# A change to a kernel

A Trainium2 kernel in raw Bass. Each change is traced through the code before it is run; then its result is given, and at the end why.

## The inputs

From the reference program:

~~~python
kernel_name = 'mk_vit_tower_d1_tok_img512_r4_b1c55b'
~~~

The reference program's inputs, by name, type and shape:

~~~text
x: float32 [64, 3, 224, 224]
L0_tok_W: float32 [128, 2352]
L0_tok_b: float32 [128]
L0_tok_class_token: float32 [1, 128]
L0_tok_pos_embed: float32 [65, 128]
L0_attn_Wx: float32 [512, 128]
L0_attn_bx: float32 [512]
L0_attn_Wfx: float32 [512, 128]
L0_attn_bfx: float32 [512]
L0_attn_Wslice: float32 [32, 64]
L0_attn_bslice: float32 [32]
L0_attn_Wq: float32 [64, 64]
L0_attn_Wk: float32 [64, 64]
L0_attn_Wv: float32 [64, 64]
L0_attn_Wout: float32 [128, 512]
L0_attn_bout: float32 [128]
L0_attn_temperature: float32 [1, 8, 1, 1]
L0_ffn_Wq: float32 [128, 128]
L0_ffn_bq: float32 [128]
L0_ffn_Wk: float32 [128, 128]
L0_ffn_bk: float32 [128]
L0_ffn_Wv: float32 [128, 128]
L0_ffn_bv: float32 [128]
L0_ffn_Wo: float32 [128, 128]
L0_ffn_bo: float32 [128]
L0_ffn_g1: float32 [128]
L0_ffn_beta1: float32 [128]
L0_ffn_g2: float32 [128]
L0_ffn_beta2: float32 [128]
L0_ffn_Wg: float32 [128, 8]
L0_ffn_bg: float32 [8]
L0_ffn_W1: float32 [8, 128, 512]
L0_ffn_b1: float32 [8, 512]
L0_ffn_W2: float32 [8, 512, 128]
L0_ffn_b2: float32 [8, 128]
~~~

## The kernel

This version passes the check below. Parts that the changes do not touch are left out, as marked.

~~~python
import concourse.bass as bass
from concourse import mybir
from contextlib import ExitStack
def vit_tower_kernel(nc, x, tok_w, tok_b, tok_cls, tok_pos,
                     wx, bx, wfx, bfx, wslice, bslice, wq, wk, wv, wout, bout, temp,
                     f_wq, f_bq, f_wk, f_bk, f_wv, f_bv, f_wo, f_bo, g1, beta1, g2, beta2,
                     wg, bg, w1, b1, w2, b2, out):
    fp32 = mybir.dt.float32
    int32 = mybir.dt.int32
    uint32 = mybir.dt.uint32
    ALU = mybir.AluOpType
    ACT = mybir.ActivationFunctionType
    AX = mybir.AxisListType.X
    B, C, IMG, _ = x.shape
    D = tok_w.shape[0]
    S = tok_pos.shape[0]
    NP = 8
    PS = IMG // NP
    NPP = NP * NP
    GI = 4
    G = B // GI
    R = GI * S
    H, M = temp.shape[1], wslice.shape[0]
    DH = wslice.shape[1]
    HH = H // 4
    Q = GI * HH
    DH2 = D // H
    E, _, HID = w1.shape
    HC = HID // D
    TAIL = PS // (C + 1)
    STEPS = PS - TAIL
    assert C == 3 and STEPS == C * TAIL and 4 * M == 128 and D == 128
    T128 = 128
    NT = (B * S) // T128 + E
    EPS = 1e-5
    UNITS = 2 * GI
    UH = H // 2
    UW = UH * S
    VW = DH2 + 1
    T_SLOT = [2, 2, 2, 3, 3, 3, 3, 3]
    T_FIRST = [0, 1, 1, 2, 2, 2, 1, 3]
# ... lines 42 to 44 left out
    LAST = G + 7
    RW = D + 4
    REG = -(-(B * S) // T128) * T128 + T128
    NONE = E * REG
    BLANK = 2 * E * T128
    ctx = ExitStack()
    with ctx:
        def sb(name, shape, dt=fp32):
            return ctx.enter_context(nc.sbuf_tensor(name, shape, dt))
        def ps(name, cols=512):
            return ctx.enter_context(nc.psum_tensor(name, [128, cols], fp32))
        def sem(name):
            return ctx.enter_context(nc.semaphore(name))
        xs_dram = nc.dram_tensor("rows_by_expert", (E * REG + E * T128, RW), fp32, kind="Internal").ap()
        blank_dram = nc.dram_tensor("blank_rows", (E * T128, RW), fp32, kind="Internal").ap()
        h_dram = nc.dram_tensor("h_rows", (B * S + BLANK, D), fp32, kind="Internal").ap()
        XCOLS = GI * NP * IMG
# ... lines 62 to 71 left out
        hT_all = sb("hT_all", [D, G, R])
        ident = sb("ident", [128, 128])
# ... lines 74 to 80 left out
        w_log = sb("w_log", [D, H * M])
        w_stp = sb("w_stp", [D, H, 2 * DH])
        woutT = sb("woutT", [128, 4, D])
        bout_col = sb("bout_col", [D, 1])
        wq_aug = sb("wq_aug", [D, D])
        wk_aug = sb("wk_aug", [D, D])
        wv_aug = sb("wv_aug", [D, D])
# ... lines 88 to 145 left out
        ps_a2 = ps("ps_a2", 1024)
        ps_a3 = ps("ps_a3")
        ps_f = ps("ps_f")
        ps_s = ps("ps_s")
        ps_e = ps("ps_e")
        s_ld = [sem(f"weights_loaded{k}") for k in range(8)]
# ... lines 152 to 154 left out
        s_dve0 = sem("setup_dve")
        s_pool0 = sem("setup_pool")
        s_pe0 = sem("setup_pe")
# ... lines 158 to 165 left out
        s_hT = sem("tokens_transposed")
        s_hTc = sem("tokens_transposed_kept")
# ... lines 168 to 251 left out
        NTH = -(-(B * S) // T128)
        NR = 4
# ... lines 254 to 261 left out
        NJ = NT // 4 + 1
# ... lines 263 to 305 left out
        s_out = sem("out_stored")
        def tile_bodies(eng, body, last=NT):
            for k in range(8):
                body(k, k // 4, k % 4)
            with eng.Fori(2, last // 4, 1) as j:
                for q in range(4):
                    body(j * 4 + q, j, q)
            for k in range(last // 4 * 4, NT + 4):
                body(k, k // 4, k % 4)
        def tile(k, lag):
            return 0 <= k - lag < NT if isinstance(k, int) else True
        def entry(t, k):
            return t[0:1, k:k + 1] if isinstance(k, int) else t[0:1, bass.ds(k, 1)]
        PACK = 4
        def tile_experts(eng, table, lag):
            held = {}
            def expert(k, j, q):
                if q == 0:
                    held[0] = eng.value_load(entry(table, j), min_val=0, max_val=E ** PACK - 1)
                if not tile(k, lag):
                    return None
                return (held[0] // E ** q) % E
            return expert
        block = ctx.enter_context(nc.Block())
        def upto(eng, s, per, g, k=None):
            n = g * per + (per if k is None else k)
            if isinstance(g, int) and n <= 0:
                return
            eng.wait_ge(s, n)
        def bodies(eng, body, end=G, start=0):
            for i in range(start, LOOP0):
                body(i, i // 2, i % 2)
            with eng.Fori(LOOP0 // 2, end // 2, 1) as j:
                for p in range(2):
                    body(j * 2 + p, j, p)
            for i in range(end, LAST):
                body(i, i // 2, i % 2)
        def part(t, g, n):
            return t[:, g * n:(g + 1) * n] if isinstance(g, int) else t[:, bass.ds(g * n, n)]
        def on(i, lag):
            return 0 <= i - lag < G if isinstance(i, int) else True
        DVE0 = {}
        n = 0
        for name in ("pad_zero", "wpad", "aug1", "aug2", "aug3", "wx1", "wx2", "wfx1", "wfx2", "wslT", "idA",
                     "pos", "cls", "itemp", "wlog", "wstp", "wout", "wvo", "negk", "wqa", "wqs", "wka", "wva"):
            n += 1
            DVE0[name] = n
        PE0 = {name: k + 1 for k, name in enumerate(("wslT", "A", "pos", "wlog", "wstp", "wout", "wvo"))}
        TB = (STEPS + 3) // 4
        wtok_nat = xbuf[1][:, 0:C * PS * PS]
        assert C * PS * PS == tok_w.shape[1]
        wpad = xbuf[1][:, C * PS * PS:C * PS * PS + STEPS * 128]
        hT_cols = hT_all[:, :, :].rearrange("p g r -> p (g r)")
        blank = [hT_cols[:, c0:c0 + E * RW].rearrange("p (e n) -> p e n", e=E) for c0 in (7 * R, 7 * R + E * RW)]
        wx_nat = x_all[0:DH, 3 * H:4 * H, :]
        wfx_nat = x_all[0:DH, 0:H, :]
        wout_nat = hT_all[:, 0:2, 0:256].rearrange("p a n -> p a n")
        wq_nat = x_all[0:DH, H, 0:DH]
        wk_nat = x_all[0:DH, H, DH:2 * DH]
        wv2 = kT[:, 0, 0:2 * DH]
        wout_raw = km[:, :, :, :].rearrange("p a h n -> p (a h n)")[:, 0:4 * D]
        wsl_nat = x_all[0:M, H + 2, 0:DH]
        wslT = x_all[0:DH, H + 3, 0:M]
# ... lines 369 to 375 left out
        itemp = hT_all[:, 3, H:2 * H]
        cls_col = hT_all[:, 3, 2 * H:2 * H + 1]
        neg_keep = hT_all[:, 3, 2 * H + 1:2 * H + 2]
        lastq = hT_all[:, 4, 0:D]
        lastk = hT_all[:, 5, 0:D]
        lastv = hT_all[:, 6, 0:D]
        natq = hT_all[:, 4, D:2 * D]
        natk = hT_all[:, 5, D:2 * D]
        natv = hT_all[:, 6, D:2 * D]
        def row(a, n=128):
            return a.rearrange("(o n) -> o n", o=1).broadcast_to([n, a.shape[0]])
        def image_of(p, b):
            return xbuf[p][:, b * NP * IMG:(b + 1) * NP * IMG]
        def load_pixels(eng, g, p, zeroed=None):
            if not isinstance(g, int) or g >= 2:
                upto(eng, s_tok, 1, g - 2)
            for b in range(GI):
                if zeroed is not None:
                    eng.wait_ge(*zeroed[b])
                for c in range(C):
                    src = x[bass.ds(g * GI + b, 1), c, :, :].rearrange("o h w -> (o h) w") if not isinstance(g, int) \
                        else x[g * GI + b, c, :, :]
                    dst = image_of(p, b)[32 * c:32 * c + PS, :].rearrange("p (a w) -> p a w", a=NP)
                    eng.dma_start(dst, src.rearrange("(a y) w -> y a w", y=PS)).then_inc(s_x[p], 16)
        def blank_rows(eng, experts):
            eng.wait_ge(s_padi, 1)
            for e in experts:
                first = eng.value_load(entry(pad_i, e), min_val=0, max_val=NONE)
                eng.dma_start(xs_dram[bass.ds(first, T128), :], blank_dram[e * T128:(e + 1) * T128, :]).then_inc(s_pads, 16)
        def sp_tail(sp):
# ... lines 406 to 410 left out
            def load(k, j, q):
                first = sp.value_load(entry(tr_i, k), min_val=0, max_val=NONE + (E - 1) * T128)
                upto(sp, s_xtP, 1, k - NR)
                upto(sp, s_xb, 1, k - NR)
                sp.dma_start(xt[:, q, :], xs_dram[bass.ds(first, T128), :]).then_inc(s_xt[q], 16)
            for k in range(3):
                load(k, 0, k)
            def body(k, j, q):
                if not isinstance(k, int) or k + 3 < NT:
                    load(k + 3, j, (q + 3) % NR)
# ... lines 421 to 425 left out
        def pool_pause(n):
            upto(nc.gpsimd, s_pause, 1, n - 1)
            nc.gpsimd.tensor_tensor(pool_pause_out[:, :], ones[0:1, 0:1], ones[0:1, 0:1], ALU.add).then_inc(s_pause, 1)
        def pool_tail(pool):
            for p in range(2):
                pool.wait_ge(s_hst[p], 16 * (G // 2))
            pool.wait_ge(s_pads, 16 * (E + 4))
            def body(k, j, q):
                if tile(k, 4):
                    upto(pool, s_z, 1, k - 4)
                    upto(pool, s_ix, 1, k - 4)
                    pool_pause(G + k - 4)
                    pool.indirect_dma_start(h_dram, bass.IndirectOffsetOnAxis(ap=idx[:, q:q + 1], axis=0),
                                            zb[:, q, :], None, compute_op=ALU.add).then_inc(s_zadd[q], 16)
                if tile(k, 3):
                    t, a = k - 3, (q + 1) % 2
                    upto(pool, s_mc, 3, t)
                    nc.gpsimd.tensor_tensor(rs_m[:, a:a + 1], ve_m[:, a:a + 1], mhalf[:, 0:1], ALU.pow).then_inc(s_mr, 1)
            tile_bodies(pool, body)
        def pe_tail(pe):
            pe.wait_ge(s_moew, 64)
            upto(pe, s_base, 1, G - 1)
            nc.tensor.transpose(ps_a1[:, 0:E * HC], b1_nat, ident[0:E * HC, 0:E * HC]).then_inc(s_b1p, 1)
            pe.wait_ge(s_pk, 1)
            expert = tile_experts(pe, pk_w2, 2)
            ps_x = (ps_s, ps_e)
            ps_y = (ps_a3, ps_f)
            def body(k, j, q):
                a, o_ = q % 2, (q + 1) % 2
                ed = expert(k, j, q)
                if tile(k, 1):
                    upto(pe, s_xtT, 1, k - 1)
                    upto(pe, s_w1c, 1, k - 1)
                    upto(pe, s_gl, 1, k - 3)
                    for c in range(HC):
                        c0 = o_ * HID + c * 128
                        mm = nc.tensor.matmul(ps_a2[:, c0:c0 + 128], w1c[:, o_, c * 128:(c + 1) * 128], xtT[:, o_, :],
                                              start=True, stop=True)
                    mm.then_inc(s_w1, 1)
                if tile(k, 0):
                    pe.wait_ge(s_xt[q], (j + 1) * 16)
                    upto(pe, s_xtT, 1, k - 2)
                    nc.tensor.transpose(ps_x[a][:, 0:D], xt[:, q, 0:D], ident[:, :]).then_inc(s_xtP, 1)
                if tile(k, 2):
                    upto(pe, s_gl, 1, k - 2)
                    upto(pe, s_rz, 1, k - 4)
                    for c in range(HC):
                        mm = nc.tensor.matmul(ps_y[a][:, 0:D], hbT[:, a, c, :],
                                              w2_sb[:, bass.ds(ed, 1), c, :].rearrange("p o n -> p (o n)"),
                                              start=(c == 0), stop=(c == HC - 1))
                    mm.then_inc(s_w2, 1)
            tile_bodies(pe, body)
        def act_tail(act):
            blank_rows(act, range(4, E))
            act.preload_act_table(ACT.Gelu)
            ps_x = (ps_s, ps_e)
            def body(k, j, q):
                a, o_ = q % 2, (q + 1) % 2
                if tile(k, 0):
                    upto(act, s_xtP, 1, k)
                    upto(act, s_w1, 1, k - 2)
                    nc.scalar.activation(xtT[:, a, :], ps_x[a][:, 0:D], ACT.Copy).then_inc(s_xtT, 1)
                if tile(k, 1):
                    upto(act, s_w1, 1, k - 1)
                    upto(act, s_w2, 1, k - 3)
                    for c in range(HC):
                        c0 = o_ * HID + c * 128
                        g = nc.scalar.activation(hbT[:, o_, c, :], ps_a2[:, c0:c0 + 128], ACT.Gelu,
                                                 bias=w1c[:, o_, HID + c:HID + c + 1])
                    g.then_inc(s_gl, 1)
            tile_bodies(act, body)
        RC = {name: k + 1 for k, name in enumerate((
            "pad", "cnt", "cmp", "nt", "ntc", "step", "le", "te", "lew", "row", "row2", "tef", "pk1", "pk1s", "pk2", "pk2s", "pki"))}
        def dve_tail(dve):
            v = nc.vector
            done = [0]
            def step(ins, name):
                done[0] += 1
                assert RC[name] == done[0], name
                ins.then_inc(s_rc, 1)
                dve.wait_ge(s_rc, done[0])
# ... lines 507 to 514 left out
            step(v.tensor_scalar(step_e[:, :], nt[:, :], -float(T128), float(REG), ALU.mult, ALU.add), "step")
# ... lines 516 to 535 left out
            ps_y = (ps_a3, ps_f)
            def body(k, j, q):
                a, o_ = q % 2, (q + 1) % 2
                ea = expert(k, j, q)
                z = tile(k, 4)
                if tile(k, 0):
                    upto(dve, s_w1, 1, k - 2)
                    upto(dve, s_gl, 1, k - 2)
                    upto(dve, s_w1c, 1, k - 1)
                    v.memset(pause[:, 1:2], 0.0)
                    v.tensor_copy(w1c[:, a, :], w1_sb[:, bass.ds(ea, 1), :].rearrange("p o n -> p (o n)")).then_inc(s_w1c, 1)
                if tile(k, 3):
                    t, d = k - 3, (q + 1) % NR
                    if not isinstance(k, int) or t >= NR:
                        dve.wait_ge(s_zadd[d], 16 * (t // NR if isinstance(k, int) else (j if q == 3 else j - 1)))
                    upto(dve, s_w2, 1, t)
                    upto(dve, s_xb, 1, t)
                    v.tensor_tensor(zb[:, d, :], xb[:, d, :], ps_y[o_][:, 0:D], ALU.add).then_inc(s_rz, 1)
                    v.tensor_copy(idx[:, d:d + 1], idf[:, d:d + 1]).then_inc(s_ix, 1)
                if tile(k, 0):
                    dve.wait_ge(s_xt[q], (j + 1) * 16)
                    v.tensor_copy(idf[:, q:q + 1], xt[:, q, D:D + 1])
                    v.tensor_tensor(xb[:, q, :], xt[:, q, 0:D], b2_bc[:, bass.ds(ea, 1), :].rearrange("p o n -> p (o n)"),
                                    ALU.add).then_inc(s_xb, 1)
                if tile(k, 3):
                    upto(dve, s_rz, 1, t)
                    v.bn_stats(st_m[:, :], zb[:, d, :]).then_inc(s_mc, 1)
                if z:
                    v.scalar_tensor_tensor(zb[:, q, :], zb[:, q, :], mv_m[:, a, 0:1], g2_bc[:, :], ALU.subtract, ALU.mult)\
                        .then_inc(s_mn, 1)
                if tile(k, 3):
                    upto(dve, s_mc, 3, t, 1)
                    v.memset(pause[:, 0:1], 0.0)
                    v.bn_aggr(mv_m[:, o_, :], st_m[:, :]).then_inc(s_mc, 1)
                if z:
                    upto(dve, s_mr, 1, k - 4)
                    upto(dve, s_mn, 1, k - 4)
                    v.scalar_tensor_tensor(zb[:, q, :], zb[:, q, :], rs_m[:, a:a + 1], beta2_bc[:, :], ALU.mult, ALU.add)\
                        .then_inc(s_z, 1)
                if tile(k, 3):
                    upto(dve, s_mc, 3, t, 2)
                    v.tensor_scalar(ve_m[:, o_:o_ + 1], mv_m[:, o_, 1:2], EPS, None, ALU.add).then_inc(s_mc, 1)
            tile_bodies(dve, body)
        @block.sync
        def _(sp):
            sp.dma_start(wtok_nat, tok_w).then_inc(s_ld[0], 16)
            sp.dma_start(pos_nat, tok_pos).then_inc(s_ld[1], 16)
            sp.dma_start(cls_col, tok_cls.rearrange("o n -> n o")).then_inc(s_ld[1], 16)
            sp.dma_start(b_tok[:, :], tok_b.rearrange("(n o) -> n o", o=1)).then_inc(s_ld[1], 16)
            load_pixels(sp, 0, 0, ((s_xzd, 1), (s_xzd, 2), (s_xz, 1), (s_xz, 2)))
            for nat, last, wd, bd_ in ((natq, lastq, f_wq, f_bq), (natk, lastk, f_wk, f_bk), (natv, lastv, f_wv, f_bv)):
                sp.dma_start(nat[0:D - 1, :], wd[0:D - 1, :]).then_inc(s_ld[5], 16)
                sp.dma_start(nat[D - 1:D, :], row(bd_, 1)).then_inc(s_ld[5], 16)
                sp.dma_start(last, wd[D - 1:D, :].broadcast_to([D, D])).then_inc(s_ld[5], 16)
            sp.dma_start(wo_sb[:, :], f_wo).then_inc(s_ld[6], 16)
            sp.dma_start(wg_sb[:, :], wg).then_inc(s_ld[6], 16)
            sp.dma_start(bo_bc[:, :], row(f_bo, S)).then_inc(s_ld[7], 16)
            sp.dma_start(g1_bc[:, :], row(g1, S)).then_inc(s_ld[7], 16)
            sp.dma_start(beta1_bc[:, :], row(beta1, S)).then_inc(s_ld[7], 16)
            sp.dma_start(bg_bc[:, :], row(bg, S)).then_inc(s_ld[7], 16)
            sp.dma_start(g2_bc[:, :], row(g2)).then_inc(s_ld[7], 16)
            sp.dma_start(beta2_bc[:, :], row(beta2)).then_inc(s_ld[7], 16)
            sp.wait_ge(s_padt, 5)
            for k, dst in enumerate((blank_dram, xs_dram[NONE:NONE + E * T128, :])):
                first = B * S + k * E * T128
                sp.dma_start(dst.rearrange("(e p) n -> p e n", p=T128), blank[k]).then_inc(s_pads, 16)
                sp.dma_start(h_dram[first:first + E * T128, :].rearrange("(e p) n -> p e n", p=T128), blank[k][:, :, 0:D])\
                  .then_inc(s_pads, 16)
            load_pixels(sp, 1, 1, tuple((s_xz, 3 + b) for b in range(GI)))
            def body(i, j, p):
                if on(i, 0) and (not isinstance(i, int) or i + 2 < G):
                    load_pixels(sp, i + 2, p)
                if on(i, 3):
                    g = i - 3
                    upto(sp, s_h2, 1, g)
                    dst = h_dram[bass.ds(g * R, R), :] if not isinstance(g, int) else h_dram[g * R:(g + 1) * R, :]
                    sp.dma_start(dst.rearrange("(b s) d -> s b d", s=S), h2[:, 1 - p, :, :]).then_inc(s_hst[1 - p], 16)
            bodies(sp, body, G - 2)
            upto(sp, s_tok, 1, G - 1)
            sp.dma_start(w1_sb[:, :, 0:HID], w1.rearrange("e c n -> c e n")).then_inc(s_moew, 16)
            sp.dma_start(w2_sb, w2.rearrange("e (c p) n -> p e c n", p=D)).then_inc(s_moew, 16)
            sp.dma_start(b1_nat, b1.rearrange("e (c n) -> (e c) n", c=HC)).then_inc(s_moew, 16)
            sp.dma_start(b2_bc, b2.rearrange("(o e) n -> o e n", o=1).broadcast_to([128, E, D])).then_inc(s_moew, 16)
            sp_tail(sp)
        @block.gpsimd
        def _(pool):
            nc.gpsimd.memset(ident[:, :], 0.0).then_inc(s_pool0, 1)
            pool.wait_ge(s_pool0, 1)
            nc.gpsimd.affine_select(out=ident[:, :], in_=ident[:, :], compare_op=ALU.not_equal, fill=1.0,
# ... lines 625 to 668 left out
            def rstd(name, s_chain, s_r, g):
                _, _, ve, rs = lnb[name]
                upto(pool, s_chain, 3, g)
                nc.gpsimd.tensor_tensor(rs[0:S, :], ve[0:S, :], mhalf[0:S, :], ALU.pow).then_inc(s_r, 1)
            def masked_k(g, u, p):
                b, hf = u // 2, u % 2
                upto(pool, s_s2p, UNITS, g, u - 1)
                kv = kT[:, p, b * S:(b + 1) * S].unsqueeze(1).broadcast_to([D, UH, S])
                mv = head_mask[:, hf * UH:(hf + 1) * UH].unsqueeze(2).broadcast_to([D, UH, S])
                nc.gpsimd.tensor_tensor(km[:, u % 2, :, :], kv, mv, ALU.mult).then_inc(s_km, 1)
            def body(i, j, p):
                g1, f1, f2, f3, f4 = i - 1, i - 4, i - 5, i - 6, i - 7
                A1, F1, F2, F3, F4 = (on(i, k) for k in (1, 4, 5, 6, 7))
                def masks(*units):
                    if F2:
                        for u in units:
                            masked_k(f2, u, 1 - p)
                if F2:
                    upto(pool, s_k, 1, f2)
                masks(0, 1)
                if F1:
                    rstd("f1", s_f1c, s_f1r, f1)
                if F3:
                    upto(pool, s_x2, 1, f3)
                    upto(pool, s_t, 1, f3 - 1)
                    nc.gpsimd.tensor_tensor(xr[:, :, :], part(x_all, f3, GI), bo_bc[:, :].unsqueeze(1).broadcast_to([S, GI, D]),
                                            ALU.add).then_inc(s_xr, 1)
                masks(2, 3)
                if A1:
                    rstd("a1", s_a1c, s_a1r, g1)
                masks(4)
                if F3:
                    rstd("f3", s_f3c, s_f3r, f3)
                masks(5)
                if F3:
                    upto(pool, s_tn, 1, f3)
                    nc.gpsimd.tensor_tensor(xr[:, :, :], xr[:, :, :], g1_bc[:, :].unsqueeze(1).broadcast_to([S, GI, D]),
                                            ALU.mult).then_inc(s_tg, 1)
                    upto(pool, s_tg, 1, f3)
                    upto(pool, s_tTp, 1, f3 - 2)
                    if not isinstance(f3, int) or f3 >= 2:
                        pool.wait_ge(s_scat[p], 16 * GI * ((f3 - 2) // 2 + 1 if isinstance(f3, int) else j - 3))
                    nc.gpsimd.tensor_tensor(ts[:, p, :, 0:D], xr[:, :, :], beta1_bc[:, :].unsqueeze(1).broadcast_to([S, GI, D]),
                                            ALU.add).then_inc(s_t, 1)
                masks(6, 7)
                if A1:
                    weights(g1, 0)
                if F4:
                    upto(pool, s_t, 1, f4)
                    upto(pool, s_id, 1, f4)
                    upto(pool, s_pos, 1, f4)
                    pool_pause(f4)
                    for b in range(GI):
                        pool.indirect_dma_start(xs_dram, bass.IndirectOffsetOnAxis(ap=pos_i[:, 1 - p, b:b + 1], axis=0),
                                                ts[:, 1 - p, b, :], None).then_inc(s_scat[1 - p], 16)
                if A1:
                    weights(g1, 1)
            def weights(g1, r):
                wv_ = w[:, 2 * r:2 * r + 2, :].rearrange("p b (h m) -> p (b h) m", m=M)
                upto(pool, s_wc, 2, g1, r + 1)
                nc.gpsimd.tensor_tensor(wv_, wv_, mx1[:, 2 * r * H:(2 * r + 2) * H].unsqueeze(2).broadcast_to([S, 2 * H, M]),
                                        ALU.mult).then_inc(s_w, 1)
            bodies(pool, body)
            pool_tail(pool)
        @block.tensor
        def _(pe):
            pe.wait_ge(s_pool0, 8)
            pe.wait_ge(s_dve0, DVE0["wpad"])
            wp = wpad.rearrange("p (s n) -> p s n", s=STEPS)
            for k in range(TB):
                if k >= 2:
                    pe.wait_ge(s_wt, k - 1)
                for q in range(4 * k, min(4 * k + 4, STEPS)):
                    last = nc.tensor.transpose(ps_a2[:, (q % 8) * 128:(q % 8) * 128 + 128], wp[:, q, :], ident[:, :])
                last.then_inc(s_pe0, 1)
            pe.wait_ge(s_ld[3], 64)
            nc.tensor.transpose(ps_a1[0:DH, 0:M], wsl_nat, ident[0:M, 0:M]).then_inc(s_pe0, 1)
            nc.tensor.matmul(ps_a1[0:DH, 128:128 + DH], wq_nat, wk_nat, start=True, stop=True).then_inc(s_pe0, 1)
            pe.wait_ge(s_ld[1], 48)
            nc.tensor.transpose(ps_a1[:, 192:192 + S], pos_nat, ident[0:S, 0:S]).then_inc(s_pe0, 1)
            def patch_products(i, p, slot, half):
                g = i
# ... lines 751 to 762 left out
            def scores(g, u, pq):
                b = u // 2
                upto(pe, s_km, UNITS, g, u + 1)
                if u == 0:
                    upto(pe, s_q, 1, g)
                upto(pe, s_s2, UNITS, g, u)
                nc.tensor.matmul(ps_s[0:S, 0:UW], qT[:, pq, b * S:(b + 1) * S],
                                 km[:, u % 2, :, :].rearrange("p h s -> p (h s)"), start=True, stop=True)\
                    .then_inc(s_s2p, 1)
            def exp_transposes(g, u):
                upto(pe, s_e2, UNITS, g, u + 1)
                upto(pe, s_eT, UNITS, g, u)
                upto(pe, s_cx, UNITS, g, u)
                for h in range(UH):
                    mm = nc.tensor.transpose(ps_e[0:S, h * S:(h + 1) * S], e2[:, u % 2, h * S:(h + 1) * S], ident[0:S, 0:S])
                mm.then_inc(s_eTp, 1)
            def contexts(g, u, pq):
                b, hf = u // 2, u % 2
                upto(pe, s_eT, UNITS, g, u + 1)
                if u == 0:
                    upto(pe, s_v2, 1, g)
                c0 = 300 + (u % 2) * UH * VW
                for h in range(UH):
                    hd = hf * UH + h
                    mm = nc.tensor.matmul(ps_e[0:S, c0 + h * VW:c0 + (h + 1) * VW], eT[:, u % 2, h * S:(h + 1) * S],
                                          va[:, pq, b, hd * VW:(hd + 1) * VW], start=True, stop=True)
                mm.then_inc(s_cp, 1)
            def token_outputs(g, jc, pw):
                hh, jj = jc // 2, jc % 2
                if jc == 0:
                    upto(pe, s_osb, 2, g)
                    upto(pe, s_wT, 1, g)
                    upto(pe, s_h2, 1, g - 1)
                upto(pe, s_ox, 4, g, jc)
                for b in range(GI):
                    mm = nc.tensor.matmul(ps_a3[:, b * S:(b + 1) * S], osb[:, b * HH + hh, jj * 128:(jj + 1) * 128],
                                          wT[:, pw, b * HH + hh, :], start=True, stop=True)
                mm.then_inc(s_oxp, 1)
            def body(i, j, p):
                g1, g2, g3, f1, f2, f3, f4 = (i - k for k in range(1, 8))
                T, A1, A2, A3, F1, F2, F3, F4 = (on(i, k) for k in range(8))
                for slot in range(8):
# ... lines 805 to 822 left out
                    if slot == 4:
# ... lines 824 to 829 left out
                        if F1:
                            upto(pe, s_q, 1, f1)
                            nc.tensor.matmul(ps_f[:, 0:R], wk_aug[:, :], xaT[:, :], start=True, stop=True).then_inc(s_kp, 1)
                    if T:
                        patch_products(i, p, slot, 0)
# ... lines 835 to 881 left out
                    if slot == 3:
# ... lines 883 to 894 left out
                        if F1:
                            upto(pe, s_xaT, 1, f1)
                            upto(pe, s_r3, 1, f3)
                            nc.tensor.matmul(ps_f[:, 0:R], wq_aug[:, :], xaT[:, :], start=True, stop=True).then_inc(s_qp, 1)
                    if slot == 4:
                        if A1:
# ... lines 901 to 975 left out
                    if T and 0 < slot < 6:
                        patch_products(i, p, slot, 1)
            pe.wait_ge(s_wt, TB)
            body(0, 0, 0)
            pe.wait_ge(s_dve0, DVE0["wslT"])
            nc.tensor.matmul(ps_f[:, 0:H * M], e_last, bsl_row.rearrange("p a n -> p (a n)"), start=True, stop=False)
            for h in range(H):
                last = nc.tensor.matmul(ps_f[:, h * M:(h + 1) * M], wx_nat[:, h, :], wslT, start=False, stop=(h == H - 1))
            last.then_inc(s_pe0, 1)
            pe.wait_ge(s_dve0, DVE0["idA"])
            for h in range(H):
                last = nc.tensor.matmul(ps_a2[:, h * 128:(h + 1) * 128], wfx_nat[:, h, :], idA, start=True, stop=True)
            last.then_inc(s_pe0, 1)
            pe.wait_ge(s_ld[4], 48)
            wo4 = wout_nat.rearrange("p a (c n) -> p a c n", c=2)
            for k in range(4):
                last = nc.tensor.transpose(ps_a3[:, k * 128:(k + 1) * 128], wo4[:, k // 2, k % 2, :], ident[:, :])
            last.then_inc(s_pe0, 1)
            pe.wait_ge(s_dve0, DVE0["wout"])
            pe.wait_ge(s_ldv, 32)
            nc.tensor.matmul(ps_a3[:, :], wv2, wout_raw, start=True, stop=True).then_inc(s_pe0, 1)
            pe.wait_ge(s_dve0, DVE0["wva"])
            pe.wait_ge(s_ld[6], 32)
            bodies(pe, body, start=1)
            pe_tail(pe)
        @block.scalar
        def _(act):
            act.dma_start(wx_nat, wx.rearrange("(h d) c -> d h c", d=DH)).then_inc(s_ld[2], 16)
            act.dma_start(wfx_nat, wfx.rearrange("(h d) c -> d h c", d=DH)).then_inc(s_ld[2], 16)
            act.dma_start(bx_nat, bx.rearrange("(h d) -> d h", d=DH), allow_slow_non_contiguous=True).then_inc(s_ld[2], 16)
            act.dma_start(bfx_nat, bfx.rearrange("(h d) -> d h", d=DH), allow_slow_non_contiguous=True).then_inc(s_ld[2], 16)
            act.dma_start(wq_nat, wq).then_inc(s_ld[3], 16)
            act.dma_start(wk_nat, wk).then_inc(s_ld[3], 16)
            act.dma_start(wsl_nat, wslice).then_inc(s_ld[3], 16)
            act.wait_ge(s_wv2, 1)
            for k in range(2):
                act.dma_start(wv2[k * DH:(k + 1) * DH, k * DH:(k + 1) * DH], wv).then_inc(s_ldv, 16)
            act.dma_start(bsl_row.rearrange("p a (h m) -> p (a h) m", m=M),
                         bslice.rearrange("(o n) -> o n", o=1).unsqueeze(1).broadcast_to([1, H, M]))\
              .then_inc(s_ld[3], 16)
            act.dma_start(wout_nat, wout.rearrange("p (a n) -> p a n", a=2)).then_inc(s_ld[4], 16)
            act.dma_start(bout_col[:, :], bout.rearrange("(n o) -> n o", o=1)).then_inc(s_ld[4], 16)
            act.dma_start(temp_bc, row(temp.rearrange("a h b c -> (a h b c)"))).then_inc(s_ld[4], 16)
            act.preload_act_table(ACT.Exp)
            def pixel_tail(n, p, c):
                if c == 0:
                    act.wait_ge(s_x[p], n * 16 * C * GI)
                px = xbuf[p].rearrange("p (a n) -> p a n", n=PS)
                copy(px[96:96 + PS, :, c * TAIL:(c + 1) * TAIL], px[32 * c:32 * c + PS, :, STEPS:PS], s_tail)
            def copy(dst, src, s):
                nc.scalar.activation(dst, src, ACT.Copy).then_inc(s, 1)
            pixel_tail(1, 0, 0)
            def body(i, j, p):
                g1, g2, g3, f1, f2, f3 = (i - k for k in range(1, 7))
                T, A1, A2, A3, F1, F2, F3 = (on(i, k) for k in range(7))
                if isinstance(i, int) and i == 7:
                    act.wait_ge(s_pads, 64)
                for slot in range(8):
                    gc_, uc, C_ = (f3, 7, F3) if slot == 0 else (f2, slot - 1, F2)
                    if C_:
                        upto(act, s_eTp, UNITS, gc_, uc + 1)
                        upto(act, s_cp, UNITS, gc_, uc - 1)
                        copy(eT[:, uc % 2, :], ps_e[0:S, 0:UW], s_eT)
                    if F2:
                        upto(act, s_s2, UNITS, f2, slot + 1)
                        nc.scalar.activation(e2[:, slot % 2, :], e2[:, slot % 2, :], ACT.Exp).then_inc(s_e2, 1)
                    if slot == 0:
                        if A1:
                            upto(act, s_hT, 1, g1)
                            copy(part(hT_all, g1, 1), hT[:, :, :].rearrange("p b s -> p (b s)").unsqueeze(1), s_hTc)
                        if A2:
                            upto(act, s_wTp, 1, g2)
                            upto(act, s_oxp, 4, g2 - 2)
                            copy(wT[:, p, :, :].rearrange("p (a q) s -> p a (q s)", a=2),
# ... lines 1050 to 1081 left out
                    if slot == 4:
# ... lines 1083 to 1086 left out
                        if A3:
                            upto(act, s_oTp, 1, g3)
                            upto(act, s_hp2, 1, g3 - 1)
                            nc.scalar.activation(oT[:, :], ps_a3[:, 0:R], ACT.Identity, bias=bout_col[:, :]).then_inc(s_oT, 1)
                        if A1:
                            upto(act, s_sub1, 2, g1, 1)
# ... lines 1093 to 1115 left out
                    if slot == 6:
                        if A3:
                            upto(act, s_hp2, 1, g3)
                            upto(act, s_x2, 1, g3 - 2)
                            if not isinstance(g3, int) or g3 >= 2:
                                act.wait_ge(s_hst[1 - p], 16 * ((g3 - 2) // 2 + 1 if isinstance(g3, int) else j - 2 + p))
                            copy(h2[:, 1 - p, :, :], ps_a3[0:S, :].rearrange("p (b n) -> p b n", b=GI), s_h2)
                        if F3:
# ... lines 1124 to 1146 left out
        def _(dve):
            v = nc.vector
            n0 = [0]
            def step(ins, name=None):
                n0[0] += 1
                if name is not None:
                    assert DVE0[name] == n0[0], (name, n0[0])
                ins.then_inc(s_dve0, 1)
                dve.wait_ge(s_dve0, n0[0])
            wp = wpad.rearrange("p (s n) -> p s n", s=STEPS)
            step(v.memset(wpad.rearrange("p (s c n) -> p s c n", s=STEPS, c=4)[:, :, :, PS:32], 0.0), "pad_zero")
# ... lines 1158 to 1167 left out
            for k in range(TB):
                dve.wait_ge(s_pe0, k + 1)
                n = min(4, STEPS - 4 * k) * 128
                v.tensor_copy(wt4[:, 512 * k:512 * k + n], ps_a2[:, (k % 2) * 512:(k % 2) * 512 + n]).then_inc(s_wt, 1)
            step(v.memset(xn[:, :, D - 1:D], 1.0), "aug1")
            step(v.memset(xa[:, :, D - 1:D], 1.0), "aug2")
            step(v.memset(va[:, :, :, :].rearrange("p a b n -> p (a b n)"), 1.0), "aug3")
            dve.wait_ge(s_ld[2], 64)
            for nat, bias, n1, n2 in ((wx_nat, bx_nat, "wx1", "wx2"), (wfx_nat, bfx_nat, "wfx1", "wfx2")):
                step(v.tensor_tensor(nat[:, :, 0:D - 1], nat[:, :, 0:D - 1],
                                     nat[:, :, D - 1:D].broadcast_to([DH, H, D - 1]), ALU.subtract), n1)
                step(v.tensor_copy(nat[:, :, D - 1:D], bias.unsqueeze(2)), n2)
            dve.wait_ge(s_pool0, 8)
            v.memset(e_last[:, 0:D - 1], 0.0)
            v.memset(e_last[:, D - 1:D], 1.0)
            dve.wait_ge(s_pe0, TB + PE0["pos"])
            v.tensor_copy(idA[:, 0:DH], ident[0:DH, 0:DH])
            step(v.tensor_copy(wslT, ps_a1[0:DH, 0:M]), "wslT")
            step(v.tensor_scalar(idA[:, DH:2 * DH], ps_a1[0:DH, 128:128 + DH], float(DH) ** -0.5, None, ALU.mult), "idA")
            step(v.tensor_copy(posT[:, :], ps_a1[:, 192:192 + S]), "pos")
            dve.wait_ge(s_ld[1], 48)
            step(v.tensor_scalar(hT[:, :, 0:1], posT[:, 0:1].unsqueeze(1).broadcast_to([D, GI, 1]), cls_col, None, ALU.mult), "cls")
            dve.wait_ge(s_ld[4], 48)
            step(v.reciprocal(itemp, temp_bc), "itemp")
            dve.wait_ge(s_pe0, TB + PE0["wlog"])
            step(v.tensor_tensor(w_log[:, :].rearrange("p (h m) -> p h m", h=H),
                                 ps_f[:, 0:H * M].rearrange("p (h m) -> p h m", h=H),
                                 itemp.unsqueeze(2).broadcast_to([D, H, M]), ALU.mult), "wlog")
            dve.wait_ge(s_pe0, TB + PE0["wstp"])
            step(v.tensor_copy(w_stp[:, :, :].rearrange("p h n -> p (h n)"), ps_a2[:, :]), "wstp")
            dve.wait_ge(s_pe0, TB + PE0["wout"])
            step(v.tensor_copy(wout_raw, ps_a3[:, :]), "wout")
            dve.wait_ge(s_pe0, TB + PE0["wvo"])
            step(v.tensor_copy(woutT[:, :, :].rearrange("p h n -> p (h n)"), ps_a3[:, :]), "wvo")
            dve.wait_ge(s_ld[5], 9 * 16)
            step(v.tensor_scalar(neg_keep, ident[:, D - 1:D], -1.0, None, ALU.add), "negk")
            step(v.scalar_tensor_tensor(wq_aug[:, :], lastq, neg_keep, natq, ALU.mult, ALU.add), "wqa")
            step(v.tensor_scalar(wq_aug[:, :], wq_aug[:, :], float(DH2) ** -0.5, None, ALU.mult), "wqs")
            step(v.scalar_tensor_tensor(wk_aug[:, :], lastk, neg_keep, natk, ALU.mult, ALU.add), "wka")
            step(v.scalar_tensor_tensor(wv_aug[:, :], lastv, neg_keep, natv, ALU.mult, ALU.add), "wva")
            dve.wait_ge(s_gapz, 2)
            v.memset(zeros[:, :], 0.0)
            dve.wait_ge(s_ld[7], 96)
            dve.wait_ge(s_iota, 13)
            def norm_sums(name, src, s_chain, g):
                st = lnb[name][0]
                for b in range(GI):
                    ins = v.bn_stats(st[0:S, b, :], src[:, b, :])
                ins.then_inc(s_chain, 1)
            def norm_moments(name, s_chain, g):
                st, mv, ve, _ = lnb[name]
                upto(dve, s_chain, 3, g, 1)
                v.memset(pause[0:S, 0:1], 0.0)
                for b in range(GI):
                    ins = v.bn_aggr(mv[0:S, b, :], st[0:S, b, :])
                ins.then_inc(s_chain, 1)
                upto(dve, s_chain, 3, g, 2)
                v.tensor_scalar(ve[0:S, :].unsqueeze(2), mv[0:S, :, 1:2], EPS, None, ALU.add).then_inc(s_chain, 1)
            def norm_stats(name, src, s_chain, g):
                norm_sums(name, src, s_chain, g)
                norm_moments(name, s_chain, g)
            def norm_apply(name, dst, src, cols, s_r, s_done, g):
                _, mv, _, rs = lnb[name]
                upto(dve, s_r, 1, g)
                for b in range(GI):
                    ins = v.tensor_scalar(dst(b), src[:, b, 0:cols], mv[0:S, b, 0:1], rs[0:S, b:b + 1],
                                          ALU.subtract, ALU.mult)
                ins.then_inc(s_done, 1)
            def body(i, j, p):
                g1, g2, g3, f1, f2, f3, f4 = (i - k for k in range(1, 8))
                T, A1, A2, A3, F1, F2, F3, F4 = (on(i, k) for k in range(8))
                psh = ps_a1[0:S, :].rearrange("p (b n) -> p b n", b=GI)
                for slot in range(8):
# ... lines 1241 to 1255 left out
                    if slot == 7:
                        if T:
# ... lines 1258 to 1260 left out
                            v.scalar_tensor_tensor(hT[:, :, 1:S], ps_t[:, 0:GI * NPP].rearrange("p (b n) -> p b n", b=GI),
                                                   b_tok[:, :], posT[:, 1:S].unsqueeze(1).broadcast_to([D, GI, NPP]),
                                                   ALU.add, ALU.mult).then_inc(s_hT, 1)
                        if on(i, 3):
                            upto(dve, s_h2, 1, g3)
                            norm_sums("f1", h2[:, 1 - p, :, :], s_f1c, g3)
                    if slot == 0:
# ... lines 1268 to 1273 left out
                        if F4:
# ... lines 1275 to 1280 left out
                            v.tensor_tensor(eqb[:, :, :], eqb[:, :, :], wsc[:, :].unsqueeze(1).broadcast_to([S, GI, E]),
                                            ALU.mult).then_inc(s_oc, 1)
                            upto(dve, s_oc, 4, f4, 3)
                            v.tensor_reduce(rmx[:, 1, :], eqb[:, :, :], AX, ALU.max).then_inc(s_oc, 1)
# ... lines 1285 to 1288 left out
                    if slot == 1:
                        if A2:
                            gp = ps_a2[:, :].rearrange("p (q n) -> p q n", q=Q)
                            upto(dve, s_gp, 1, g2)
                            v.tensor_scalar(rn[:, :].unsqueeze(2), gp[:, :, D - 1:D], EPS, None, ALU.add).then_inc(s_gc, 1)
                            upto(dve, s_gc, 2, g2, 1)
                            v.reciprocal(rn[:, :], rn[:, :]).then_inc(s_gc, 1)
                            upto(dve, s_gc, 2, g2)
                            upto(dve, s_vp, 1, g2 - 1)
                            v.tensor_tensor(gn[:, :, :], gp, rn[:, :].unsqueeze(2).broadcast_to([128, Q, 128]),
                                            ALU.mult).then_inc(s_gn, 1)
                    if slot == 3:
                        if F3:
# ... lines 1302 to 1309 left out
                    if slot == 4:
                        if F4:
# ... lines 1312 to 1317 left out
                            v.tensor_tensor(base[:, :], base[:, :], ps_s[0:S, c1:c1 + E], ALU.add).then_inc(s_base, 1)
                            v.tensor_tensor(rkb[:, :, :], rkb[:, :, :], ohb[:, :, :], ALU.mult).then_inc(s_rkc, 1)
                            upto(dve, s_rkc, 3, f4, 2)
                            v.tensor_reduce(pos_f[:, :], rkb[:, :, :], AX, ALU.add).then_inc(s_rkc, 1)
# ... lines 1322 to 1325 left out
                    if slot == 5:
# ... lines 1327 to 1335 left out
                        if F3:
                            if not isinstance(f3, int) or f3 >= 2:
                                dve.wait_ge(s_scat[p], 16 * GI * ((f3 - 2) // 2 + 1 if isinstance(f3, int) else j - 3))
                            tid = ts[:, p, :, D:D + 1]
                            v.tensor_scalar(tid, tid, float(2 * R), None, ALU.add).then_inc(s_id, 1)
                    if slot == 6 and A2:
                        upto(dve, s_aexp, 1, g2)
# ... lines 1343 to 1346 left out
                        v.tensor_tensor(sc[:, :, :], sc[:, :, :], smx[:, :].unsqueeze(2).broadcast_to([128, Q, M]),
                                        ALU.mult).then_inc(s_ac, 1)
                        upto(dve, s_ac, 4, g2)
                        upto(dve, s_osp, 1, g2 - 1)
# ... lines 1351 to 1353 left out
                    if C_:
                        c0 = 300 + (uc % 2) * UH * VW
                        cv = ps_e[0:S, c0:c0 + UH * VW].rearrange("p (h n) -> p h n", h=UH)
                        upto(dve, s_cp, UNITS, gc_, uc + 1)
                        v.reciprocal(rcx[:, uc % 2, :].unsqueeze(2), cv[:, :, DH2:VW]).then_inc(s_cr, 1)
                        upto(dve, s_cr, UNITS, gc_, uc + 1)
                        if uc == 0:
# ... lines 1361 to 1382 left out
                            upto(dve, s_gtp, 1, f3)
                            v.tensor_tensor(glb[:, :, :], ps_f[0:S, 0:GI * E].rearrange("p (b n) -> p b n", b=GI),
                                            bg_bc[:, :].unsqueeze(1).broadcast_to([S, GI, E]), ALU.add).then_inc(s_gt, 1)
            def weight_sums(g1, r):
                m = mx1[:, 2 * r * H:(2 * r + 2) * H]
                upto(dve, s_exp1, 2, g1, r + 1)
                v.tensor_reduce(m, w[:, 2 * r:2 * r + 2, :].rearrange("p b (h m) -> p (b h) m", m=M), AX, ALU.add).then_inc(s_ws, 1)
                upto(dve, s_ws, 2, g1, r + 1)
                v.reciprocal(m, m).then_inc(s_wc, 1)
            def self_max(dve, v, g1, r):
                lv = ps_a1[0:S, :].rearrange("p (a m) -> p a m", m=M)
                upto(dve, s_lg, 2, g1, r + 1)
                v.tensor_reduce(mx1[:, 2 * r * H:(2 * r + 2) * H], lv, AX, ALU.max).then_inc(s_mx1, 1)
                upto(dve, s_mx1, 2, g1, r + 1)
                upto(dve, s_gp, 1, g1 - 1)
                v.tensor_tensor(w[:, 2 * r:2 * r + 2, :].rearrange("p b (h m) -> p (b h) m", m=M), lv,
                                mx1[:, 2 * r * H:(2 * r + 2) * H].unsqueeze(2).broadcast_to([S, 2 * H, M]), ALU.subtract)\
                    .then_inc(s_sub1, 1)
            bodies(dve, body)
            dve_tail(dve)
_INS = ['x', 'L0_tok_W', 'L0_tok_b', 'L0_tok_class_token', 'L0_tok_pos_embed',
        'L0_attn_Wx', 'L0_attn_bx', 'L0_attn_Wfx', 'L0_attn_bfx', 'L0_attn_Wslice', 'L0_attn_bslice',
        'L0_attn_Wq', 'L0_attn_Wk', 'L0_attn_Wv', 'L0_attn_Wout', 'L0_attn_bout', 'L0_attn_temperature',
        'L0_ffn_Wq', 'L0_ffn_bq', 'L0_ffn_Wk', 'L0_ffn_bk', 'L0_ffn_Wv', 'L0_ffn_bv', 'L0_ffn_Wo', 'L0_ffn_bo',
        'L0_ffn_g1', 'L0_ffn_beta1', 'L0_ffn_g2', 'L0_ffn_beta2', 'L0_ffn_Wg', 'L0_ffn_bg',
        'L0_ffn_W1', 'L0_ffn_b1', 'L0_ffn_W2', 'L0_ffn_b2']
_OUTS = [((64, 65, 128), 'float32')]
def kernel(**inputs):
    import numpy as _np
    import concourse.bacc as _bacc
    from concourse import mybir as _mybir
    from concourse.bass_utils import run_bass_kernel_spmd as _run
    nc = _bacc.Bacc("TRN2", target_bir_lowering=False, num_devices=1)
    arrays, args = {}, []
    for name in _INS:
        a = _np.ascontiguousarray(inputs[name])
        arrays[f"in_{name}"] = a
        args.append(nc.dram_tensor(f"in_{name}", a.shape, _mybir.dt.from_np(a.dtype), kind="ExternalInput").ap())
    for i, (shape, dtype) in enumerate(_OUTS):
        dt = _mybir.dt.from_np(_np.dtype(dtype))
        args.append(nc.dram_tensor(f"out_{i}", shape, dt, kind="ExternalOutput").ap())
# ... lines 1424 to 1427 left out
~~~

## The check

Each version is built for the chip and then run in the instruction-level simulator with its race detector on. The run must end, and the outputs must be finite and agree with the reference within bounds. A version can fail by a data race, a semaphore race, a deadlock, NaN or inf, wrong values, a read of memory that it has not written, or a refusal by the build. The simulator fills memory that was never written with NaN and refuses most reads of bytes that still belong to an earlier tile. The race detector takes semaphore waits and drains, with what follows from them, as order. Queue order serves between TensorE's matmuls and transposes, except in the row-tile case below; on another engine it does not order a compute instruction's write after an earlier compute instruction's read, whatever the distance. It also counts as data races, when nothing orders them, two engines on one PSUM bank and 32-partition quadrant, reads included; two matmuls from different row tiles of one tiling mode into one bank and quadrant; and two Pool instructions in which different Q7 cores both read or both write the same 16 partitions, the cores being counted from each operand's start partition. A wait on an engine's compute instruction covers its earlier compute instructions. Most reads of SBUF or PSUM bytes last written under another tensor's name are refused, padding included.

## Change 1, to the kernel above

~~~diff
--- before.py
+++ after.py
@@ -347,7 +347,7 @@
         DVE0 = {}
         n = 0
         for name in ("pad_zero", "wpad", "aug1", "aug2", "aug3", "wx1", "wx2", "wfx1", "wfx2", "wslT", "idA",
-                     "pos", "cls", "itemp", "wlog", "wstp", "wout", "wvo", "negk", "wqa", "wqs", "wka", "wva"):
+                     "pos", "cls", "itemp", "wlog", "wstp", "wout", "negk", "wqa", "wqs", "wka", "wva", "wvo"):
             n += 1
             DVE0[name] = n
         PE0 = {name: k + 1 for k, name in enumerate(("wslT", "A", "pos", "wlog", "wstp", "wout", "wvo"))}
@@ -991,12 +991,15 @@
             for k in range(4):
                 last = nc.tensor.transpose(ps_a3[:, k * 128:(k + 1) * 128], wo4[:, k // 2, k % 2, :], ident[:, :])
             last.then_inc(s_pe0, 1)
-            pe.wait_ge(s_dve0, DVE0["wout"])
+            pe.wait_ge(s_dve0, DVE0["wlog"])
+            body(1, 0, 1)
+            pe.wait_ge(s_dve0, DVE0["wva"])
             pe.wait_ge(s_ldv, 32)
             nc.tensor.matmul(ps_a3[:, :], wv2, wout_raw, start=True, stop=True).then_inc(s_pe0, 1)
-            pe.wait_ge(s_dve0, DVE0["wva"])
+            body(2, 1, 0)
+            pe.wait_ge(s_dve0, DVE0["wvo"])
             pe.wait_ge(s_ld[6], 32)
-            bodies(pe, body, start=1)
+            bodies(pe, body, start=3)
             pe_tail(pe)
         @block.scalar
         def _(act):
@@ -1028,6 +1031,10 @@
             def body(i, j, p):
                 g1, g2, g3, f1, f2, f3 = (i - k for k in range(1, 7))
                 T, A1, A2, A3, F1, F2, F3 = (on(i, k) for k in range(7))
+                if isinstance(i, int) and i == 1:
+                    act.wait_ge(s_pe0, TB + PE0["wout"])
+                if isinstance(i, int) and i == 3:
+                    act.wait_ge(s_dve0, DVE0["wva"])
                 if isinstance(i, int) and i == 7:
                     act.wait_ge(s_pads, 64)
                 for slot in range(8):
@@ -1189,22 +1196,6 @@
             step(v.tensor_scalar(hT[:, :, 0:1], posT[:, 0:1].unsqueeze(1).broadcast_to([D, GI, 1]), cls_col, None, ALU.mult), "cls")
             dve.wait_ge(s_ld[4], 48)
             step(v.reciprocal(itemp, temp_bc), "itemp")
-            dve.wait_ge(s_pe0, TB + PE0["wlog"])
-            step(v.tensor_tensor(w_log[:, :].rearrange("p (h m) -> p h m", h=H),
-                                 ps_f[:, 0:H * M].rearrange("p (h m) -> p h m", h=H),
-                                 itemp.unsqueeze(2).broadcast_to([D, H, M]), ALU.mult), "wlog")
-            dve.wait_ge(s_pe0, TB + PE0["wstp"])
-            step(v.tensor_copy(w_stp[:, :, :].rearrange("p h n -> p (h n)"), ps_a2[:, :]), "wstp")
-            dve.wait_ge(s_pe0, TB + PE0["wout"])
-            step(v.tensor_copy(wout_raw, ps_a3[:, :]), "wout")
-            dve.wait_ge(s_pe0, TB + PE0["wvo"])
-            step(v.tensor_copy(woutT[:, :, :].rearrange("p h n -> p (h n)"), ps_a3[:, :]), "wvo")
-            dve.wait_ge(s_ld[5], 9 * 16)
-            step(v.tensor_scalar(neg_keep, ident[:, D - 1:D], -1.0, None, ALU.add), "negk")
-            step(v.scalar_tensor_tensor(wq_aug[:, :], lastq, neg_keep, natq, ALU.mult, ALU.add), "wqa")
-            step(v.tensor_scalar(wq_aug[:, :], wq_aug[:, :], float(DH2) ** -0.5, None, ALU.mult), "wqs")
-            step(v.scalar_tensor_tensor(wk_aug[:, :], lastk, neg_keep, natk, ALU.mult, ALU.add), "wka")
-            step(v.scalar_tensor_tensor(wv_aug[:, :], lastv, neg_keep, natv, ALU.mult, ALU.add), "wva")
             dve.wait_ge(s_gapz, 2)
             v.memset(zeros[:, :], 0.0)
             dve.wait_ge(s_ld[7], 96)
@@ -1398,7 +1389,25 @@
                 v.tensor_tensor(w[:, 2 * r:2 * r + 2, :].rearrange("p b (h m) -> p (b h) m", m=M), lv,
                                 mx1[:, 2 * r * H:(2 * r + 2) * H].unsqueeze(2).broadcast_to([S, 2 * H, M]), ALU.subtract)\
                     .then_inc(s_sub1, 1)
-            bodies(dve, body)
+            body(0, 0, 0)
+            dve.wait_ge(s_pe0, TB + PE0["wlog"])
+            step(v.tensor_tensor(w_log[:, :].rearrange("p (h m) -> p h m", h=H),
+                                 ps_f[:, 0:H * M].rearrange("p (h m) -> p h m", h=H),
+                                 itemp.unsqueeze(2).broadcast_to([D, H, M]), ALU.mult), "wlog")
+            dve.wait_ge(s_pe0, TB + PE0["wstp"])
+            step(v.tensor_copy(w_stp[:, :, :].rearrange("p h n -> p (h n)"), ps_a2[:, :]), "wstp")
+            dve.wait_ge(s_pe0, TB + PE0["wout"])
+            step(v.tensor_copy(wout_raw, ps_a3[:, :]), "wout")
+            dve.wait_ge(s_ld[5], 9 * 16)
+            step(v.tensor_scalar(neg_keep, ident[:, D - 1:D], -1.0, None, ALU.add), "negk")
+            step(v.scalar_tensor_tensor(wq_aug[:, :], lastq, neg_keep, natq, ALU.mult, ALU.add), "wqa")
+            step(v.tensor_scalar(wq_aug[:, :], wq_aug[:, :], float(DH2) ** -0.5, None, ALU.mult), "wqs")
+            step(v.scalar_tensor_tensor(wk_aug[:, :], lastk, neg_keep, natk, ALU.mult, ALU.add), "wka")
+            step(v.scalar_tensor_tensor(wv_aug[:, :], lastv, neg_keep, natv, ALU.mult, ALU.add), "wva")
+            body(1, 0, 1)
+            dve.wait_ge(s_pe0, TB + PE0["wvo"])
+            step(v.tensor_copy(woutT[:, :, :].rearrange("p h n -> p (h n)"), ps_a3[:, :]), "wvo")
+            bodies(dve, body, start=2)
             dve_tail(dve)
 _INS = ['x', 'L0_tok_W', 'L0_tok_b', 'L0_tok_class_token', 'L0_tok_pos_embed',
         'L0_attn_Wx', 'L0_attn_bx', 'L0_attn_Wfx', 'L0_attn_bfx', 'L0_attn_Wslice', 'L0_attn_bslice',
~~~

### Trace

1. The hunks, in order.
 - `DVE0`: "wvo" moves from before "negk" to the end; "negk".."wva" become 18..22 and "wvo" 23.
 - PE setup: wait "wlog", `body(1, 0, 1)`, wait "wva", the `ps_a3` product of `wv2` and `wout_raw`, `body(2, 1, 0)`, wait "wvo", `bodies(..., start=3)`.
 - ACT `body`: at i=1 a wait on `s_pe0` for "wout"; at i=3 a wait on `s_dve0` for "wva".
 - DVE setup: eleven block lines from "wlog" on leave, with their `s_pe0` and `s_ld[5]` waits.
 - DVE end: `body(0,0,0)`, wlog, wstp, wout, negk..wva, `body(1,0,1)`, wvo, `bodies(start=2)`.

2. Counting `s_dve0`. The printed names give pad_zero=1, wslT=10, idA=11, pos=12, cls=13, itemp=14, wlog=15, wstp=16, wout=17, negk=18, wqa=19, wqs=20, wka=21, wva=22, wvo=23. The moved code issues steps in exactly that order, so `assert DVE0[name] == n0[0]` holds. Each step still waits for its own count before the next instruction. `step` and `n0` are in the same function, and `self_max` and `weight_sums` are defined before the new `body(0, 0, 0)` call. Names and counts agree.

3. Counting `s_pe0`. The PE still emits TB increments, then wslT, A, pos, wlog, wstp, wout, wvo. The ACT wait is TB+6, met by the last `ps_a3` transpose, which the PE issues before `body(1)`. All increments are on one engine, in order.

4. Do the bodies each run once? PE: 0, 1, 2 by hand, then `range(3, LOOP0)`. DVE: 0, 1, then from 2. `LOOP0` is in the omitted lines 42 to 44, but ACT and PE still use it for the same Fori start, and the static test `i == 7` in ACT implies it exceeds 7. The j, p arguments (0,1) and (1,0) equal i//2 and i%2.

5. Does the earlier ACT copy overwrite setup data in `hT_all`? At i=1 ACT copies group 0 into `part(hT_all, 0, 1)`, and `wout_nat` is `hT_all[:, 0:2, 0:256]`. Formerly `s_hT` came after all DVE setup; now DVE `body(0)` raises it before wlog. The PE reads `wout_nat` in the "wout" transposes, and `act.wait_ge(s_pe0, TB + PE0["wout"])` stands before the copy. At i=2 group 1 is covered by the same wait. At i=3 group 2, and at i=4 group 3 (`itemp`, `neg_keep`), then `lastq`, `lastk`, `lastv` with `natq`.. in groups 4 to 6: the wait for "wva"=22 stands before them, and wva is the last reader. Closed by the two added lines.

6. `ps_f` and `w_log`. The PE writes `ps_f` for wlog; the DVE reads it in step 15, and the PE waits 15 before `body(1)`. Group 0's logits read `w_log` in `body(1)` after that wait. Closed for any `ps_f` use in `body(1)`.

7. `ps_a2` is not covered by that wait: step 16 copies it into `w_stp` while the PE may already be in `body(1)`. Which `body(1)` work touches `ps_a2`? Its printed consumer is `gp` at DVE slot 1 of stage A2. `self_max` waits `s_gp` of g1-1 before rewriting `w`, so that product reads `w`. Group 0's `w` comes from DVE `body(1)`, after step 22, through ACT's exp and Pool's `weights`. A wait on it therefore puts the PE write after step 16. The ACT copy of `wT` has 8 × 65 = 520 columns in two halves and also derives from `w`. The `patch_products` output is read from `ps_t`. The PE lines themselves are omitted, but these dependencies order them.

8. `w_stp` before use: PE `body(2)` is the first with A2, and it follows the wait for 22, beyond wstp=16. `woutT` is needed for the token output at A3, first i=3, after the wait for 23. The ACT reads `oT` from `ps_a3` only under A3. `wq_aug`, `wk_aug` and `wv_aug` serve F stages, from i=4, and `wo_sb`, `wg_sb` likewise, after `s_ld[6]`.

9. `ps_a3`. The "wout" transposes are read by step 17; the wvo product follows the wait for 22. Could `body(1)` leave live data in `ps_a3` that the product clobbers? Printed uses are `token_outputs`, `oT` and `h2`, all of A3 data. If a hidden A1 transpose of `xn` used this bank, its input would come from DVE `body(1)`, after step 17, and its copy would have to be finished before the logits in the same body. Next, `body(2)` on the PE runs before the wait for 23: could it write `ps_a3` during the DVE copy? `token_outputs(g, 0)` waits `s_osb`, 2 per group. For group 0 that needs `gn` from DVE `body(2)`, and the DVE issues that body only after `step(... "wvo")` has waited. New group-1 norm data likewise needs DVE `body(2)`. Ordered by data on the printed lines.

10. `wv2` is in `kT` and `wout_raw` in `km`. `masked_k` writes `km` under F2, first at i=5, and `kT` is written under F1, first at i=4. The PE reads both before `body(2)`. `wait_ge(s_ldv, 32)` is kept, and the DVE writes `wout_raw` at 17 before the PE's wait for 22.

11. Is there a cycle? The DVE `body(0)` needs PE `body(0)`, which comes before the setup products. Steps 15 to 17 need PE products that wait only for wslT=10, idA=11 and `s_ld[4]`. PE `body(1)` waits 15, then its A1 data from DVE `body(1)`; the DVE reaches that after 22 with no wait on PE `body(1)`. The DVE's wait for wvo comes after its whole `body(1)`, including the slot 7 `hT` write of group 1, so PE `body(1)` can finish. PE `body(2)` may wait on DVE `body(2)`, which the DVE starts once the wvo product, already issued, is done. ACT at i=1 waits on PE work that needs ACT `body(0)` alone; at i=3 it waits for 22, independent of ACT `body(3)`. The chain is acyclic.

12. The waits `s_gapz`, `s_ld[7]` and `s_iota` now precede wlog. SP issues the `s_ld[7]` loads before `s_padt`, with pixel waits on zeroing only. The Pool lines 625 to 668 that raise `s_gapz` and `s_iota` are left out; no printed line makes them depend on steps 15 to 23.

13. DVE neighbours. `body(0)` has only T, writing `hT[:, :, 1:S]` from `ps_t`; `posT` and `b_tok` were complete by steps 12 and `s_ld[1]`. No operand kind is new.

14. No printed fault survives. The riskiest access is step 16's read of `ps_a2` beside PE `body(1)`, closed by the dependence on `w`; next is step 23's read of `ps_a3` beside PE `body(2)`, closed by `upto(pe, s_osb, 2, g)`. The remaining risk is in omitted PE and Pool lines. The forecast is that the version passes.

Verdict before the run: it passes the check (chance of passing: 79 in 100).

### Result

The version passed the check.

## Why change 1 passed

A near version failed with a data race:

~~~text
RaceCondition: Single-core race (core 0)
WRITE(hT_all) without proper synchronization with prior op READ(hT_all) which is PE instruction #63, but this WRITE is only synchronized with PE instructions through #45.
Prior Instruction I-1674 :  PE Matmult wait:S[weights_loaded4]>=48 out=[dt.float32@ps_a3_set:[[512, 128], [1, 128]]] in=[dt.float32@ident_set:[[128, 128], [1, 128]], dt.float32@hT_all_set:[[4160, 128], [1, 128]]] start_tensor_calc=True stop_tensor_calc=True is_transpose=True tile_size=(128, 128) tile_position=(0, 0) 
[cut]
~~~

From that version to this one:

~~~diff
--- before.py
+++ after.py
@@ -1032,4 +1032,8 @@
                 g1, g2, g3, f1, f2, f3 = (i - k for k in range(1, 7))
                 T, A1, A2, A3, F1, F2, F3 = (on(i, k) for k in range(7))
+                if isinstance(i, int) and i == 1:
+                    act.wait_ge(s_pe0, TB + PE0["wout"])
+                if isinstance(i, int) and i == 3:
+                    act.wait_ge(s_dve0, DVE0["wva"])
                 if isinstance(i, int) and i == 7:
                     act.wait_ge(s_pads, 64)
~~~

The weak point was `hT_all`, which holds setup weights and later receives the transposed tokens. ACT's copy into `part(hT_all, g1, 1)` overwrites group 0 at i=1, while `wout_nat = hT_all[:, 0:2, 0:256]` feeds the PE "wout" transposes.

Before the change, DVE finished every setup step before `body(0)`, so `upto(act, s_hT, 1, g1)` implied those reads were done. Now DVE `body(0)` raises `s_hT` before "wlog", so that wait no longer implies them.

The near version lacks only the two waits in the printed hunk. Its message names a write of `hT_all` unordered with PE #63, a `Matmult` with `is_transpose=True` behind `S[weights_loaded4]>=48`, that is, a "wout" transpose; the write knew PE only through #45. The writer is cut off; likely it is ACT's i=1 copy. `act.wait_ge(s_pe0, TB + PE0["wout"])` supplies the missing order.

The second wait, for "wva", stands before the copies into groups 3 to 6 (`itemp`, `neg_keep`, `lastq` to `natv`), read by DVE through step 22; `upto(act, s_hT, 1, g1)` at i=2 already implies it, since DVE `body(1)` follows wva. No run of a version missing it alone is shown.

The deciding rule, from the check and the message, is that an overwrite needs a semaphore path from the earlier read on another engine. The Trainium skill agrees that engines synchronize only through semaphores.

On a chip. No chip run of this version is shown, and a pass in the simulator leaves that open.

The trace in hindsight. Step 5 decided it: it named the earlier `s_hT`, the `wout_nat` overlap and both added waits, which is the fault the near version shows. Steps 7, 9 and 12 lean on left-out PE and Pool lines; step 9's remark that a hidden transpose copy "would have to be finished before the logits" is a guess. The pass settles in the simulator the doubts about `ps_a2`, `ps_a3` and a cycle through `s_gapz` or `s_iota`. Step 14 ranks `ps_a2` as riskiest, while the near version broke at `hT_all`.

To carry over. When a loop's first iterations move ahead of setup work, list every setup buffer that shares memory with a loop buffer, and check that each overwrite waits for the setup reads that the old order implied.
